# Reordered side-step schedule on all engines (gating first, soma later), per-bank read-out semaphores, and a gate product split across two places

A Trainium2 kernel in raw Bass, reviewed for correctness before it was run.

## The reference

~~~python
import numpy as np
import jax
import jax.numpy as jnp
def _softmax(x, axis=-1):
    return jax.nn.softmax(x, axis=axis)
def _gelu(x):
    return jax.nn.gelu(x, approximate=True)
def _silu(x):
    return jax.nn.silu(x)
def _sigmoid(x):
    return jax.nn.sigmoid(x)
def _layernorm(x, axis=-1, eps=1e-05):
    m = jnp.mean(x, axis=axis, keepdims=True)
    v = jnp.var(x, axis=axis, keepdims=True)
    return (x - m) / jnp.sqrt(v + eps)
def _scatter_add(tgt, idx, src, axis=0):
    return tgt.at[idx].add(src)
def _segment_sum(src, seg, n):
    return jax.ops.segment_sum(src, seg, n)
kernel_name = 'mk_cond_resid_d2_seqx_r4_dbf965'
def setup_inputs(seed: int=0):
    np.random.seed(seed)
    _w = jnp.asarray
    def _rec_inputs():
        import jax
        import jax.numpy as jnp
        _rk = jax.random.key(seed)
        x = 7.22e-05 + 1 * jax.random.normal(jax.random.fold_in(_rk, 1), (8, 512, 256), jnp.float32)
        _lenS = 512 - jax.random.randint(jax.random.fold_in(_rk, 7), (8,), 0, max(1, 512 // 4) + 1, jnp.int32)
        _lenS2 = 512 - jax.random.randint(jax.random.fold_in(_rk, 8), (8,), 0, max(1, 512 // 4) + 1, jnp.int32)
        condB_tauraws = -5.74692 + 0.777674 * jax.random.normal(jax.random.fold_in(_rk, 11), (8,), jnp.float32)
        cond_256 = -0.000235209 + 0.019331 * jax.random.normal(jax.random.fold_in(_rk, 12), (8, 64), jnp.float32)
        condB_bn2 = jnp.zeros((8,), jnp.float32)
        cond_1024 = -4.10585e-05 + 0.0199478 * jax.random.normal(jax.random.fold_in(_rk, 14), (8, 256), jnp.float32)
        itok_B_0_2 = jax.random.randint(jax.random.fold_in(_rk, 15), (8,), 0, 3, jnp.int32)
        return (x, condB_tauraws, cond_256, condB_bn2, cond_1024, itok_B_0_2)
    x, condB_tauraws, cond_256, condB_bn2, cond_1024, itok_B_0_2 = _rec_inputs()
    def _L0_cond_setup():
        import jax, jax.numpy as jnp
        import numpy as np
        import math
        B, T, E, D = (4, 512, 256, 4)
        def _tau_init(t):
            a = 0.1 ** (1.0 / max(t - 1, 1))
            tt = -math.log(max(a, 1e-10))
            return math.log(math.exp(tt) - 1 + 1e-10)
        def causal_ema(b, tau_raw):
            alpha = jnp.exp(-jax.nn.softplus(tau_raw)).astype(b.dtype)
            def step(h, bt):
                h = alpha * h + bt
                return (h, h)
            h0 = jnp.zeros((b.shape[0], b.shape[2]), b.dtype)
            _, hs = jax.lax.scan(step, h0, jnp.swapaxes(b, 0, 1))
            return jnp.swapaxes(hs, 0, 1)
        key = jax.random.key(seed)
        ks = jax.random.split(key, 10)
        s = 0.02
        return {'x': jax.random.normal(ks[0], (B, T, E), jnp.float32), 'tau_ctx': jnp.float32(_tau_init(max(T // 2, 4))), 'tau_raws': jnp.array([_tau_init(max(T // 2 ** i, 2)) for i in range(D)], jnp.float32), 'Wg': jax.random.normal(ks[1], (E, 2 * E), jnp.float32) * s, 'bg': jnp.full((E,), -0.5, jnp.float32), 'Wn1': jax.random.normal(ks[2], (E // 4, E), jnp.float32) * s, 'bn1': jnp.zeros((E // 4,), jnp.float32), 'Wn2': jax.random.normal(ks[3], (D, E // 4), jnp.float32) * s, 'bn2': jnp.zeros((D,), jnp.float32), 'blend': jax.random.normal(ks[4], (D, E), jnp.float32) * s, 'Wsoma': jax.random.normal(ks[5], (E, E), jnp.float32) * s, 'bsoma': jnp.zeros((E,), jnp.float32), 'Wtemp': jax.random.normal(ks[6], (E, E), jnp.float32) * s, 'btemp': jnp.zeros((E,), jnp.float32), 'Wout': jax.random.normal(ks[7], (E, E), jnp.float32) * s, 'gamma': jnp.ones((E,), jnp.float32), 'beta': jnp.zeros((E,), jnp.float32)}
    _L0_cond_all = _L0_cond_setup()
    _L0_cond_in = {k: v for k, v in _L0_cond_all.items() if k in ('tau_ctx', 'Wg', 'bg', 'Wn1', 'bn1', 'Wsoma', 'bsoma', 'Wtemp', 'btemp', 'Wout', 'gamma', 'beta')}
    del _L0_cond_all
    def _L1_cond_setup():
        import jax, jax.numpy as jnp
        import numpy as np
        B, S, D, F, E = (8, 256, 256, 1024, 4)
        def _dense(x, wi, wo):
            return jax.nn.relu(x @ wi) @ wo
        key = jax.random.key(seed)
        ks = jax.random.split(key, 10)
        scale = 0.02
        return {'hidden_states': jax.random.normal(ks[0], (B, S, D), jnp.float32), 'type_idx': jax.random.randint(ks[1], (B,), 0, 3, jnp.int32), 'expert_wi': jax.random.normal(ks[2], (E, D, F), jnp.float32) * scale, 'expert_wo': jax.random.normal(ks[3], (E, F, D), jnp.float32) * scale, 'share_wi': jax.random.normal(ks[4], (3, D, F), jnp.float32) * scale, 'share_wo': jax.random.normal(ks[5], (3, F, D), jnp.float32) * scale, 'gate_vecs': jnp.array([[0.22, 0.22, 0.2, 0.2], [0.2, 0.22, 0.22, 0.2], [0.2, 0.2, 0.22, 0.22]], jnp.float32), 'gate_w1': jax.random.normal(ks[6], (4 * D, D), jnp.float32) * scale, 'gate_w2': jax.random.normal(ks[7], (D, 4), jnp.float32) * scale}
    _L1_cond_all = _L1_cond_setup()
    _L1_cond_in = {k: v for k, v in _L1_cond_all.items() if k in ('expert_wi', 'expert_wo', 'share_wi', 'share_wo', 'gate_vecs', 'gate_w1', 'gate_w2')}
    del _L1_cond_all
    return {'x': x, 'condB_tauraws': condB_tauraws, 'cond_256': cond_256, 'condB_bn2': condB_bn2, 'cond_1024': cond_1024, 'itok_B_0_2': itok_B_0_2, 'L0_cond_tau_ctx': _L0_cond_in['tau_ctx'], 'L0_cond_Wg': _L0_cond_in['Wg'], 'L0_cond_bg': _L0_cond_in['bg'], 'L0_cond_Wn1': _L0_cond_in['Wn1'], 'L0_cond_bn1': _L0_cond_in['bn1'], 'L0_cond_Wsoma': _L0_cond_in['Wsoma'], 'L0_cond_bsoma': _L0_cond_in['bsoma'], 'L0_cond_Wtemp': _L0_cond_in['Wtemp'], 'L0_cond_btemp': _L0_cond_in['btemp'], 'L0_cond_Wout': _L0_cond_in['Wout'], 'L0_cond_gamma': _L0_cond_in['gamma'], 'L0_cond_beta': _L0_cond_in['beta'], 'L1_cond_expert_wi': _L1_cond_in['expert_wi'], 'L1_cond_expert_wo': _L1_cond_in['expert_wo'], 'L1_cond_share_wi': _L1_cond_in['share_wi'], 'L1_cond_share_wo': _L1_cond_in['share_wo'], 'L1_cond_gate_vecs': _L1_cond_in['gate_vecs'], 'L1_cond_gate_w1': _L1_cond_in['gate_w1'], 'L1_cond_gate_w2': _L1_cond_in['gate_w2']}
def reference(x, condB_tauraws, cond_256, condB_bn2, cond_1024, itok_B_0_2, L0_cond_tau_ctx, L0_cond_Wg, L0_cond_bg, L0_cond_Wn1, L0_cond_bn1, L0_cond_Wsoma, L0_cond_bsoma, L0_cond_Wtemp, L0_cond_btemp, L0_cond_Wout, L0_cond_gamma, L0_cond_beta, L1_cond_expert_wi, L1_cond_expert_wo, L1_cond_share_wi, L1_cond_share_wo, L1_cond_gate_vecs, L1_cond_gate_w1, L1_cond_gate_w2):
    import jax
    import jax.numpy as jnp
    def _L0_cond_ref(x, tau_ctx, tau_raws, Wg, bg, Wn1, bn1, Wn2, bn2, blend, Wsoma, bsoma, Wtemp, btemp, Wout, gamma, beta):
        import jax, jax.numpy as jnp
        import numpy as np
        import math
        B, T, E, D = (4, 512, 256, 4)
        def _tau_init(t):
            a = 0.1 ** (1.0 / max(t - 1, 1))
            tt = -math.log(max(a, 1e-10))
            return math.log(math.exp(tt) - 1 + 1e-10)
        def causal_ema(b, tau_raw):
            alpha = jnp.exp(-jax.nn.softplus(tau_raw)).astype(b.dtype)
            def step(h, bt):
                h = alpha * h + bt
                return (h, h)
            h0 = jnp.zeros((b.shape[0], b.shape[2]), b.dtype)
            _, hs = jax.lax.scan(step, h0, jnp.swapaxes(b, 0, 1))
            return jnp.swapaxes(hs, 0, 1)
        ctx = causal_ema(x, tau_ctx)
        gate_in = jnp.concatenate([x, ctx], axis=-1)
        wg = jax.nn.sigmoid(jnp.einsum('btc,ec->bte', gate_in, Wg) + bg)
        gated = x * wg
        h1 = jax.nn.gelu(jnp.einsum('btc,hc->bth', x, Wn1) + bn1, approximate=False)
        mod = 0.5 + jax.nn.sigmoid(jnp.einsum('bth,dh->btd', h1, Wn2) + bn2)
        traces = jax.vmap(lambda tau, m: causal_ema(gated * m[..., None], tau))(tau_raws, jnp.moveaxis(mod, -1, 0))
        blend_w = jax.nn.softmax(blend, axis=0)
        temporal = jnp.einsum('dbtc,dc->btc', traces, blend_w)
        gate = jax.nn.sigmoid(jnp.einsum('btc,ec->bte', temporal, Wtemp) + btemp)
        soma = jax.nn.gelu(jnp.einsum('btc,ec->bte', x, Wsoma) + bsoma, approximate=False)
        out = jnp.einsum('btc,ec->bte', soma * gate, Wout)
        mu = out.mean(-1, keepdims=True)
        var = out.var(-1, keepdims=True)
        return (out - mu) / jnp.sqrt(var + 1e-05) * gamma + beta
    def _L1_cond_ref(hidden_states, type_idx, expert_wi, expert_wo, share_wi, share_wo, gate_vecs, gate_w1, gate_w2):
        import jax, jax.numpy as jnp
        import numpy as np
        B, S, D, F, E = (8, 256, 256, 1024, 4)
        def _dense(x, wi, wo):
            return jax.nn.relu(x @ wi) @ wo
        s0 = _dense(hidden_states, share_wi[0], share_wo[0])
        s1 = _dense(hidden_states, share_wi[1], share_wo[1])
        s2 = _dense(hidden_states, share_wi[2], share_wo[2])
        idx_a = type_idx
        idx_b = type_idx + 1
        out_a = jnp.einsum('bsf,bfd->bsd', jax.nn.relu(jnp.einsum('bsd,bdf->bsf', hidden_states, expert_wi[idx_a])), expert_wo[idx_a])
        out_b = jnp.einsum('bsf,bfd->bsd', jax.nn.relu(jnp.einsum('bsd,bdf->bsf', hidden_states, expert_wi[idx_b])), expert_wo[idx_b])
        p = jax.nn.softmax(gate_vecs / 0.1, axis=-1)
        wa = p[type_idx, idx_a][:, None, None]
        wb = p[type_idx, idx_b][:, None, None]
        expert_out = out_a * wa + out_b * wb
        gi = jnp.concatenate([expert_out[:, 0], s0[:, 0], s1[:, 0], s2[:, 0]], axis=-1)
        g = jax.nn.softmax(jax.nn.relu(gi @ gate_w1) @ gate_w2, axis=-1)
        out = expert_out * g[:, 0, None, None] + s0 * g[:, 1, None, None] + s1 * g[:, 2, None, None] + s2 * g[:, 3, None, None]
        return out
    x = x + _L0_cond_ref(x, L0_cond_tau_ctx, condB_tauraws, L0_cond_Wg, L0_cond_bg, L0_cond_Wn1, L0_cond_bn1, cond_256, condB_bn2, cond_1024, L0_cond_Wsoma, L0_cond_bsoma, L0_cond_Wtemp, L0_cond_btemp, L0_cond_Wout, L0_cond_gamma, L0_cond_beta)
    x = x + _L1_cond_ref(x, itok_B_0_2, L1_cond_expert_wi, L1_cond_expert_wo, L1_cond_share_wi, L1_cond_share_wo, L1_cond_gate_vecs, L1_cond_gate_w1, L1_cond_gate_w2)
    return x
_drawn_inputs = setup_inputs
def setup_inputs(seed=0):
    import zlib
    import numpy as np
    out = dict(_drawn_inputs(seed))
    spreads = {'condB_bn2': (0.0, 2.0),
     'L0_cond_bg': (-0.5, 0.6),
     'L0_cond_bn1': (0.0, 2.0),
     'L0_cond_bsoma': (0.0, 0.1),
     'L0_cond_btemp': (0.0, 0.336),
     'L0_cond_gamma': (1.0, 0.2),
     'L0_cond_beta': (0.0, 0.1)}
    factors = {'condB_tauraws': 8.0,
     'cond_256': 8.0,
     'cond_1024': 44.502,
     'L0_cond_Wn1': 8.0,
     'L1_cond_expert_wi': 4.935,
     'L1_cond_expert_wo': 4.151,
     'L1_cond_gate_vecs': 40.102,
     'L1_cond_gate_w1': 8.0,
     'L1_cond_gate_w2': 8.0}
    for name, (base, spread) in spreads.items():
        noise = np.random.default_rng([zlib.crc32(name.encode()), seed]).standard_normal(out[name].shape)
        drawn = base * np.exp(spread * noise) if base else spread * noise
        out[name] = jnp.asarray(drawn.astype(out[name].dtype))
    for name, factor in factors.items():
        out[name] = (out[name] * factor).astype(out[name].dtype)
    return out
~~~

## The kernel before

This version passed the check below.

Parts that the change does not touch are left out, as marked.

~~~python
from contextlib import ExitStack
import numpy as np
import concourse.bass as bass
from concourse import mybir
ALU = mybir.AluOpType
ACT = mybir.ActivationFunctionType
F32 = mybir.dt.float32
F32R = mybir.dt.float32r
I32 = mybir.dt.int32
AX_X = mybir.AxisListType.X
P = 128
B, T, E = 8, 512, 256
CT = E // P
D = 8
H1 = 64
F = 1024
NE = 4
NS = 3
TYPES = 3
FFNS = NS + 2
UF = F // 2
UT = UF // P
UNITS = FFNS * F // UF
TPF = F // P
SLOTS = FFNS * TPF
LAG = 2
NU = 4
TT = T // P
LN_EPS = 1e-5
W_GATE, W_SOMA, W_TEMP, W_OUT, W_N1, W_N2, W_ALL = np.cumsum(
    [0, 2 * CT * E, CT * E, CT * E, CT * E, CT * P, P]).tolist()
(C_BG, C_BSOMA, C_BTEMP, C_GAMMA, C_BETA, C_BN1, C_BN2, C_BLEND, C_TAU, C_GV, C_GW2, C_ALL) = np.cumsum(
    [0, CT, CT, CT, CT, CT, 1, 1, CT * D, D + 1, TYPES * NE, CT * 4]).tolist()
PLAN_TENSOR = {
    2: ["soma"], 3: ["gate_hidden"], 4: ["gate_logits"], 5: ["mod_hidden"], 7: ["mod"], 8: ["wgate"],
    28: ["tgate"], 31: ["out"], 34: ["turn"],
}
PLAN_SCALAR = {
    1: ["x_hi"], 3: ["soma", "ctx_hi"], 5: ["gate_exp"], 6: ["mod_hidden"], 8: ["mod"], 9: ["wgate"],
    27: ["temp_hi"], 29: ["tgate"], 30: ["sg_hi"], 33: ["ln_sqrt"], 35: ["turn"], 36: ["x2_hi"],
}
PLAN_VECTOR = {
    1: ["gate_part", "x_lo"], 2: ["ctx_scan"], 3: ["gate_spread", "ctx_lo"], 4: ["gate_max"],
    5: ["gate_soft", "mix01"], 6: ["mod_hidden_lo", "mix2"], 7: ["mix3"], 10: ["gated"],
    27: ["temp_lo"], 30: ["sg", "sg_lo"], 32: ["ln_stats"], 33: ["ln_norm"], 36: ["x2", "x2_lo"],
}
for _d in range(D):
    PLAN_VECTOR[11 + 2 * _d] = [f"ema_in{_d}"]
    PLAN_VECTOR[12 + 2 * _d] = [f"ema_out{_d}"]
PLAN_SYNC = {
    0: ["x"], 7: ["store"], 8: ["mod"], 9: ["modb0", "modb1"], 14: ["modb2"], 18: ["modb3"],
}
LAST_SLOT = 36
GATING = {"gate_hidden", "gate_logits", "gate_exp", "gate_part", "gate_spread", "gate_max", "gate_soft",
          "mix01", "mix2", "mix3", "store"}
def later(count):
    return not isinstance(count, int) or count > 0
class Period:
    def __init__(self, n, f, n_parity, f_parity, aux_before):
        self.n, self.f, self.n_parity, self.f_parity = n, f, n_parity, f_parity
        order = []
        if n is not None:
            order += ["soma"]
        if f is not None:
            order += ["gating"]
        if n is not None:
            order += ["mod", "wgate", "tgate", "out", "turn"]
        self.aux = {name: aux_before + i for i, name in enumerate(order)}
    def steps(self, plan, slot):
        for name in plan.get(slot, ()):
            if (self.f if name in GATING else self.n) is not None:
                yield name
def build(nc, x, w_ctx, params, types_row, types_all, shared_wi, shared_wo, expert_wi, expert_wo,
          gate_w1, out):
    mod_scratch = nc.dram_tensor("mod_scratch", [D, T], F32, kind="Internal").ap()
    with ExitStack() as ctx:
        def sb(name, shape, dt=F32):
            return ctx.enter_context(nc.sbuf_tensor(name, shape, dt))
        def sem(name):
            return ctx.enter_context(nc.semaphore(name))
        def sems(name, n):
            return [sem(f"{name}{i}") for i in range(n)]
        raw_wi = sb("raw_wi", [P, 2, CT * UF])
        raw_wo = sb("raw_wo", [P, 2, UT * E])
        wi_hi = sb("wi_hi", [P, 2, CT * UF], F32R)
# ... lines 86 to 91 left out
        wc_lo = sb("wc_lo", [P, W_ALL], F32R)
        gw1 = sb("gw1", [P, 8, E])
        par = sb("par", [P, C_ALL])
        types_sb = sb("types_sb", [1, B], I32)
        types_b = sb("types_b", [P, B], I32)
        types_f = sb("types_f", [P, B])
        y = sb("y", [P, 4, CT, T])
        x2 = sb("x2", [P, 2, CT, T])
        x2_hi = sb("x2_hi", [P, 2, CT, T], F32R)
        x2_lo = sb("x2_lo", [P, 2, CT, T], F32R)
        xt = sb("xt", [P, CT, T])
        xg_hi = sb("xg_hi", [P, CT, T], F32R)
# ... lines 104 to 107 left out
        temporal = sb("temporal", [P, CT, T])
        soma = sb("soma", [P, CT, T])
        gates = sb("gates", [P, CT, T])
        trace = sb("trace", [P, CT, T])
# ... lines 112 to 139 left out
        ps_up = [ctx.enter_context(nc.psum_tensor(f"ps_up{i}", [P, T], F32)) for i in range(NU)]
        ps_down = [ctx.enter_context(nc.psum_tensor(f"ps_down{i}", [P, T], F32)) for i in range(CT)]
        ps_aux = [ctx.enter_context(nc.psum_tensor(f"ps_aux{i}", [P, T], F32)) for i in range(2)]
# ... lines 143 to 211 left out
        def drive(eng, mixture, beside):
            aux_ctx, aux_both = 6, 7
            beside_all = lambda p: [beside(s, k, p) for k in range(SLOTS) for s in p_steps(p, k)]
            def p_steps(p, k):
                return list(p.steps(PLANS[eng], k))
            def run(b, parity, p, last):
                for k in range(SLOTS):
                    mixture(b, k, parity, last)
# ... lines 220 to 235 left out
        PLANS = {"sync": PLAN_SYNC, "tensor": PLAN_TENSOR, "scalar": PLAN_SCALAR, "vector": PLAN_VECTOR,
                 "gpsimd": {}}
        ENGINES = {"sync": nc.sync, "tensor": nc.tensor, "scalar": nc.scalar, "vector": nc.vector,
# ... lines 239 to 244 left out
        def _(sp):
# ... lines 246 to 256 left out
            def source(shared, experts, b, u):
# ... lines 258 to 265 left out
                return experts[bass.ds(e, 1), half].rearrange("o p f -> (o p) f")
            def mixture(b, k, parity, last):
                m = k // 4
                if k % 4 == 0 and not (last and m + 3 >= UNITS):
# ... lines 270 to 272 left out
            def beside(step, k, p):
# ... lines 274 to 279 left out
                elif step == "mod":
                    sp.wait_ge(mod_ready, n + 1)
                    sp.dma_start(mod_scratch, mod[:, :]).then_inc(mod_stored, 16)
                elif step.startswith("modb"):
                    q = int(step[-1])
                    if q == 0:
                        sp.wait_ge(mod_stored, n * 16 + 16)
                    if q >= 2:
                        sp.wait_ge(ema_in, n * (2 * D) + 4 * (q - 1))
                    sp.dma_start(modb[:, q % 2, :, :], mod_scratch[2 * q:2 * q + 2, :].partition_broadcast(P))\
                        .then_inc(modb_loaded[q % 2], 16)
                elif step == "store":
                    sp.wait_ge(mixed, f * 8 + 8)
                    row = out[f] if isinstance(f, int) else out[bass.ds(f, 1)].rearrange("o p f -> (o p) f")
                    sp.dma_start(row, x2[:, p.f_parity, :, :].rearrange("p c t -> p (c t)")).then_inc(out_stored, 16)
            sp.dma_start(par[:, :], params).then_inc(par_loaded, 16)
            sp.dma_start(y[:, :, :, :].rearrange("p i c t -> p (i c t)")[:, 0:W_ALL], w_ctx[0]).then_inc(wc_loaded, 16)
# ... lines 297 to 304 left out
            load_wo(0, 1)
            sp.dma_start(gw1[:, :, :].rearrange("p k e -> p (k e)"), gate_w1).then_inc(gw1_loaded, 16)
            next(way)
            load_wi(0, 2)
# ... lines 309 to 313 left out
        def _(pe):
            def product(ps, w_hi, w_lo, x_hi, x_lo, start, stop):
                pe.matmul(ps, w_hi, x_hi, start=start, stop=False)
                pe.matmul(ps, w_hi, x_lo, start=False, stop=False)
                return pe.matmul(ps, w_lo, x_hi, start=False, stop=stop)
            def up(b, k, parity):
                u, j = k // UT, k % UT
                if k == 0:
                    pe.wait_ge(x2_split, b + 1)
                if j == 0:
                    pe.wait_ge(wi_ready, b * UNITS + (u + 1))
                ps = ps_up[k % NU][:, :]
                for c in range(CT):
                    at = slice(c * UF + j * P, c * UF + (j + 1) * P)
                    mm = product(ps, wi_hi[:, u % 2, at], wi_lo[:, u % 2, at], x2_hi[:, parity, c, :],
                                 x2_lo[:, parity, c, :], c == 0, c == CT - 1)
                mm.then_inc(up_done, 1)
            def down(b, k):
                u, j = k // UT, k % UT
                ffn = k // TPF
                if k % TPF == 0:
                    if ffn == 0:
                        if later(b * 2):
                            pe.wait_ge(experts_ready, b * 2)
                    else:
                        pe.wait_ge(y_ready, b * 4 + ffn)
                if j == 0:
                    pe.wait_ge(wo_ready, b * UNITS + (u + 1))
                pe.wait_ge(hid_ready, b * SLOTS + (k + 1))
                for c in range(CT):
                    at = slice(j * E + c * P, j * E + (c + 1) * P)
                    mm = product(ps_down[c][:, :], wo_hi[:, u % 2, at], wo_lo[:, u % 2, at], hid_hi[:, k % NU, :],
                                 hid_lo[:, k % NU, :], k % TPF == 0, k % TPF == TPF - 1)
                mm.then_inc(down_done, 1)
            def mixture(b, k, parity, last):
                if k + LAG < SLOTS:
                    up(b, k + LAG, parity)
                elif not last:
                    up(b + 1, k + LAG - SLOTS, 1 - parity)
                down(b, k)
            def project(p, stage, first, terms):
                for m in range(CT):
                    if later(p.aux[stage]):
                        pe.wait_ge(aux_free[m], p.aux[stage])
                    for i, (w, xh, xl) in enumerate(terms):
                        at = slice(w + m * P, w + (m + 1) * P)
                        mm = product(ps_aux[m][:, :], wc_hi[:, at], wc_lo[:, at], xh, xl, i == 0, i == len(terms) - 1)
                    mm.then_inc(aux_ready[m], 1)
            def beside(step, k, p):
                n, f = p.n, p.f
                x_terms = lambda w: [(w + c * E, xg_hi[:, c, :], xg_lo[:, c, :]) for c in range(CT)]
                c_terms = lambda w: [(w + c * E, ct_hi[:, c, :], ct_lo[:, c, :]) for c in range(CT)]
                if step == "soma":
                    pe.wait_ge(x_ready, n + 1)
                    project(p, "soma", 0, x_terms(W_SOMA))
                elif step == "mod_hidden":
                    if later(p.aux["mod"]):
                        pe.wait_ge(aux_free[0], p.aux["mod"])
                    for c in range(CT):
                        at = slice(W_N1 + c * P, W_N1 + (c + 1) * P)
                        mm = product(ps_aux[0][:, :], wc_hi[:, at], wc_lo[:, at], xg_hi[:, c, :], xg_lo[:, c, :],
                                     c == 0, c == CT - 1)
                    mm.then_inc(aux_ready[0], 1)
                elif step == "mod":
                    pe.wait_ge(modh_split, n + 1)
                    if later(p.aux["mod"]):
                        pe.wait_ge(aux_free[1], p.aux["mod"])
                    at = slice(W_N2, W_N2 + P)
                    product(ps_aux[1][:, :], wc_hi[:, at], wc_lo[:, at], modh_hi[:, :], modh_lo[:, :], True, True)\
                        .then_inc(aux_ready[1], 1)
                elif step == "wgate":
                    pe.wait_ge(ctx_split, n + 1)
                    project(p, "wgate", 0, x_terms(W_GATE) + c_terms(W_GATE + CT * E))
                elif step == "tgate":
                    pe.wait_ge(temp_split, n + 1)
                    project(p, "tgate", 0, c_terms(W_TEMP))
                elif step == "out":
                    pe.wait_ge(sg_split, n + 1)
# ... lines 392 to 403 left out
                elif step == "turn":
                    pe.wait_ge(normed_ready, n + 1)
                    for c in range(CT):
                        if later(p.aux["turn"]):
                            pe.wait_ge(aux_free[c], p.aux["turn"])
                        for t in range(TT):
                            mm = pe.transpose(ps_aux[c][:, t * P:(t + 1) * P], normed[:, t, c * P:(c + 1) * P], ident[:, :])
                        mm.then_inc(aux_ready[c], 1)
                elif step == "gate_hidden":
                    pe.wait_ge(gate_part, f * 8 + 8)
                    if later(p.aux["gating"]):
                        pe.wait_ge(aux_free[0], p.aux["gating"])
                    for c in range(CT):
                        mm = pe.matmul(ps_aux[0][:, c:c + 1], gpart[:, c * P:(c + 1) * P], ones[:, 0:1],
                                       start=True, stop=True)
                    mm.then_inc(aux_ready[0], 1)
                elif step == "gate_logits":
                    pe.wait_ge(gate_spread, f * 2 + 2)
                    if later(p.aux["gating"]):
                        pe.wait_ge(aux_free[1], p.aux["gating"])
                    for c in range(CT):
                        mm = pe.matmul(ps_aux[1][:, 0:4], gspread[:, c, :], par[:, C_GW2 + 4 * c:C_GW2 + 4 * c + 4],
# ... lines 426 to 437 left out
        def _(act):
            def hi(out_ap, in_ap):
                return act.activation(out_ap, in_ap, ACT.Copy)
            def both(t):
                return t[:, :, :].rearrange("p c t -> p (c t)")
            def wi_round(b, u):
                b, u, count, buf = unit_of(b, u)
                act.wait_ge(wi_loaded[buf], b * (UNITS // 2 * 16) + 16 * (u // 2 + 1))
                if later(count * UT - UT):
                    act.wait_ge(up_done, count * UT - UT)
                hi(wi_hi[:, buf, :], raw_wi[:, buf, :]).then_inc(wi_hi_ready, 1)
            def wo_round(b, u):
                b, u, count, buf = unit_of(b, u)
                act.wait_ge(wo_loaded[buf], b * (UNITS // 2 * 16) + 16 * (u // 2 + 1))
                if later(count * UT - UT):
                    act.wait_ge(down_done, count * UT - UT)
                hi(wo_hi[:, buf, :], raw_wo[:, buf, :]).then_inc(wo_hi_ready, 1)
            def relu(b, k):
                act.wait_ge(up_done, b * SLOTS + (k + 1))
                if later(b * SLOTS + (k + 1 - NU)):
                    act.wait_ge(down_done, b * SLOTS + (k + 1 - NU))
                act.activation(hid_hi[:, k % NU, :], ps_up[k % NU][:, :], ACT.Relu).then_inc(hid_hi_ready, 1)
            def read_out(b, ffn, b_known):
                act.wait_ge(down_done, b * SLOTS + (ffn + 1) * TPF)
                if ffn == 0:
                    if later(b * 8):
                        act.wait_ge(mixed, b * 8)
                if ffn == NS:
                    act.wait_ge(wa_ready, b + 1)
                for c in range(CT):
                    scale = wa_now[:, 0:1] if ffn == NS else 1.0
                    last = act.activation(y[:, (ffn + 1) % (NS + 1), c, :], ps_down[c][:, :], ACT.Copy, scale=scale)
                last.then_inc(y_ready, 1)
            def mixture(b, k, parity, last):
                if k % TPF == 0 and k > 0:
                    read_out(b, k // TPF - 1, None)
                if k + LAG < SLOTS:
                    relu(b, k + LAG)
                elif not last:
                    relu(b + 1, k + LAG - SLOTS)
                m = k // 4
                if k % 4 == 0 and not (last and m + 1 >= UNITS):
                    wo_round(b, m + 1)
                if k % 4 == 2 and not (last and m + 2 >= UNITS):
                    wi_round(b, m + 2)
            def beside(step, k, p):
                n, f = p.n, p.f
                if step == "x_hi":
                    act.wait_ge(x_loaded, n * 16 + 16)
                    hi(both(xg_hi), both(xt)).then_inc(x_hi_ready, 1)
                elif step == "ctx_hi":
                    act.wait_ge(ctx_ready, n * 2 + 2)
                    hi(both(ct_hi), both(ctxt)).then_inc(ctx_hi_ready, 1)
                elif step == "soma":
                    for c in range(CT):
                        act.wait_ge(aux_ready[c], p.aux["soma"] + 1)
                        act.activation(soma[:, c, :], ps_aux[c][:, :], ACT.Gelu, bias=col(C_BSOMA, c))\
                            .then_inc(aux_free[c], 1)
                elif step == "mod_hidden":
                    act.wait_ge(aux_ready[0], p.aux["mod"] + 1)
                    act.activation(modh[:, :], ps_aux[0][:, :], ACT.Gelu, bias=col(C_BN1)).then_inc(aux_free[0], 1)
                    act.wait_ge(aux_free[0], p.aux["mod"] + 1)
                    hi(modh_hi[:, :], modh[:, :]).then_inc(modh_hi_ready, 1)
                elif step == "mod":
                    act.wait_ge(aux_ready[1], p.aux["mod"] + 1)
                    act.activation(mod[:, :], ps_aux[1][0:D, :], ACT.Sigmoid, bias=par[0:D, C_BN2:C_BN2 + 1])\
                        .then_inc(aux_free[1], 1)
                    act.wait_ge(aux_free[1], p.aux["mod"] + 1)
                    act.nop().then_inc(mod_ready, 1)
                elif step in ("wgate", "tgate"):
                    bias = {"wgate": C_BG, "tgate": C_BTEMP}[step]
                    for c in range(CT):
                        act.wait_ge(aux_ready[c], p.aux[step] + 1)
                        act.activation(gates[:, c, :], ps_aux[c][:, :], ACT.Sigmoid, bias=col(bias, c))\
                            .then_inc(aux_free[c], 1)
                elif step == "temp_hi":
                    act.wait_ge(ema_sum, n * (2 * D) + 2 * D)
                    hi(both(ct_hi), both(temporal)).then_inc(temp_hi_ready, 1)
# ... lines 516 to 521 left out
                elif step == "turn":
                    if later((n - 1) * 16):
                        act.wait_ge(out_stored, (n - 1) * 16)
                    for c in range(CT):
                        act.wait_ge(aux_ready[c], p.aux["turn"] + 1)
                        act.activation(x2[:, p.n_parity, c, :], ps_aux[c][:, :], ACT.Identity, bias=col(C_BETA, c),
                                       scale=col(C_GAMMA, c)).then_inc(aux_free[c], 1)
                elif step == "x2_hi":
                    act.wait_ge(x2_ready, n * 2 + 2)
                    hi(both(x2_hi[:, p.n_parity, :, :]), both(x2[:, p.n_parity, :, :])).then_inc(x2_hi_ready, 1)
                elif step == "gate_exp":
                    act.wait_ge(aux_ready[1], p.aux["gating"] + 1)
                    act.wait_ge(gate_max, f + 1)
                    act.activation(gexp[:, :], ps_aux[1][:, 0:4], ACT.Exp, bias=gmax[:, :], accum_out=gsum[:, :])\
                        .then_inc(gate_exp, 1)
            way = drive("scalar", mixture, beside)
            act.wait_ge(wc_loaded, 16)
# ... lines 539 to 545 left out
            for t in range(TYPES):
                act.activation(pairs[:, t, :], par[:, C_GV + t * NE:C_GV + (t + 1) * NE], ACT.Exp,
                               bias=soft[:, 4 + t:5 + t], scale=10.0, accum_out=soft[:, 7 + t:8 + t])\
                    .then_inc(alpha_exp, 1)
            wi_round(0, 0)
            wo_round(0, 0)
            wi_round(0, 1)
            next(way)
            relu(0, 0)
            relu(0, 1)
            for _ in way:
                pass
        @block.vector
        def _(dve):
            def lo(out_ap, in_ap, hi_ap):
                return dve.tensor_tensor(out_ap, in_ap, f32(hi_ap), ALU.subtract)
            def both(t):
                return t[:, :, :].rearrange("p c t -> p (c t)")
            def relu_lo(b, k):
                dve.wait_ge(hid_hi_ready, b * SLOTS + (k + 1))
                dve.scalar_tensor_tensor(hid_lo[:, k % NU, :], ps_up[k % NU][:, :], 0.0, f32(hid_hi[:, k % NU, :]),
                                         ALU.max, ALU.subtract).then_inc(hid_ready, 1)
            def add_expert_b(b):
                dve.wait_ge(down_done, b * SLOTS + SLOTS)
                dve.wait_ge(y_ready, b * 4 + 4)
                for c in range(CT):
                    dve.scalar_tensor_tensor(y[:, 0, c, :], ps_down[c][:, :], wa_now[:, 1:2], y[:, 0, c, :],
                                             ALU.mult, ALU.add).then_inc(experts_ready, 1)
            def pick_weights(b):
                if later(b * 2):
                    dve.wait_ge(experts_ready, b * 2)
                source = wab[:, :, b] if isinstance(b, int) else wab[:, :, bass.ds(b, 1)].rearrange("p a o -> p (a o)")
                dve.tensor_copy(wa_now[:, :], source).then_inc(wa_ready, 1)
            def mixture(b, k, parity, last):
                if k == 0 and not (isinstance(b, int) and b == 0):
                    add_expert_b(b - 1)
                if k + LAG < SLOTS:
                    relu_lo(b, k + LAG)
                elif not last:
                    relu_lo(b + 1, k + LAG - SLOTS)
                if k == 0:
                    pick_weights(b)
            def mix(f, parity, i):
                if i == 0:
                    dve.wait_ge(gate_soft, f * 2 + 2)
                for c in range(CT):
                    if i:
                        dve.wait_ge(mixed, f * 8 + (2 * i - 1 + c))
                    dve.scalar_tensor_tensor(x2[:, parity, c, :], y[:, i, c, :], g[:, i:i + 1], x2[:, parity, c, :],
                                             ALU.mult, ALU.add).then_inc(mixed, 1)
            def beside(step, k, p):
                n, f = p.n, p.f
                if step == "x_lo":
                    dve.wait_ge(x_hi_ready, n + 1)
                    lo(both(xg_lo), both(xt), both(xg_hi)).then_inc(x_ready, 1)
                elif step == "ctx_scan":
                    for c in range(CT):
                        dve.tensor_tensor_scan(ctxt[:, c, :], alpha[:, D:D + 1].broadcast_to([P, T]), xt[:, c, :], 0.0,
                                               ALU.mult, ALU.add).then_inc(ctx_ready, 1)
                elif step == "ctx_lo":
                    dve.wait_ge(ctx_hi_ready, n + 1)
                    lo(both(ct_lo), both(ctxt), both(ct_hi)).then_inc(ctx_split, 1)
                elif step == "mod_hidden_lo":
                    dve.wait_ge(modh_hi_ready, n + 1)
                    lo(modh_lo[:, :], modh[:, :], modh_hi[:, :]).then_inc(modh_split, 1)
                elif step == "gated":
                    for c in range(CT):
                        dve.wait_ge(aux_free[c], p.aux["wgate"] + 1)
                        dve.tensor_tensor(gates[:, c, :], gates[:, c, :], xt[:, c, :], ALU.mult).then_inc(gated_ready, 1)
                elif step.startswith("ema_in"):
                    d = int(step[-1])
                    if d == 0:
                        dve.wait_ge(gated_ready, n * 2 + 2)
                    if d % 2 == 0:
                        dve.wait_ge(modb_loaded[d // 2 % 2], n * 32 + 16 * (d // 4 + 1))
                    for c in range(CT):
                        if d:
                            dve.wait_ge(ema_sum, n * (2 * D) + (2 * d - 1 + c))
                        dve.scalar_tensor_tensor(trace[:, c, :], modb[:, d // 2 % 2, d % 2, :], 0.5, gates[:, c, :],
                                                 ALU.add, ALU.mult).then_inc(ema_in, 1)
                    dve.wait_ge(ema_in, n * (2 * D) + (2 * d + 1))
                    dve.tensor_tensor_scan(trace[:, 0, :], alpha[:, d:d + 1].broadcast_to([P, T]), trace[:, 0, :], 0.0,
                                           ALU.mult, ALU.add).then_inc(ema_trace, 1)
                elif step.startswith("ema_out"):
                    d = int(step[-1])
                    dve.wait_ge(ema_in, n * (2 * D) + (2 * d + 2))
                    dve.tensor_tensor_scan(trace[:, 1, :], alpha[:, d:d + 1].broadcast_to([P, T]), trace[:, 1, :], 0.0,
                                           ALU.mult, ALU.add).then_inc(ema_trace, 1)
                    for c in range(CT):
                        dve.wait_ge(ema_trace, n * (2 * D) + (2 * d + 1 + c))
                        if d == 0:
                            last = dve.tensor_scalar(temporal[:, c, :], trace[:, c, :], blend_w[:, c, 0:1], None, ALU.mult)
                        else:
                            last = dve.scalar_tensor_tensor(temporal[:, c, :], trace[:, c, :], blend_w[:, c, d:d + 1],
                                                            temporal[:, c, :], ALU.mult, ALU.add)
                        last.then_inc(ema_sum, 1)
                elif step == "temp_lo":
                    dve.wait_ge(temp_hi_ready, n + 1)
                    lo(both(ct_lo), both(temporal), both(ct_hi)).then_inc(temp_split, 1)
                elif step == "sg":
                    for c in range(CT):
                        dve.wait_ge(aux_free[c], p.aux["tgate"] + 1)
                        dve.tensor_tensor(gates[:, c, :], gates[:, c, :], soma[:, c, :], ALU.mult).then_inc(sg_ready, 1)
                elif step == "sg_lo":
                    dve.wait_ge(sg_hi_ready, n + 1)
                    lo(both(xg_lo), both(gates), both(xg_hi)).then_inc(sg_split, 1)
                elif step == "ln_stats":
                    for t in range(TT):
                        dve.wait_ge(aux_ready[t // 2], p.aux["out"] + 1)
# ... lines 655 to 657 left out
                    for t in range(TT):
                        last = dve.bn_aggr(meanvar[:, t, :], stats[:, t, :])
                    last.then_inc(meanvar_ready, 1)
                elif step == "ln_norm":
                    dve.wait_ge(std_ready, n + 1)
                    dve.reciprocal(rstd[:, :], std[:, :]).then_inc(rstd_ready, 1)
                    dve.wait_ge(rstd_ready, n + 1)
                    for t in range(TT):
                        last = dve.tensor_scalar(normed[:, t, :], ps_aux[t // 2][:, (t % 2) * E:(t % 2 + 1) * E],
                                                 meanvar[:, t, 0:1], rstd[:, t:t + 1], ALU.subtract, ALU.mult)
                        if t % 2 == 1:
                            last.then_inc(aux_free[t // 2], 1)
                    dve.wait_ge(aux_free[1], p.aux["out"] + 1)
                    dve.nop().then_inc(normed_ready, 1)
                elif step == "x2":
                    for c in range(CT):
                        dve.wait_ge(aux_free[c], p.aux["turn"] + 1)
                        dve.tensor_tensor(x2[:, p.n_parity, c, :], x2[:, p.n_parity, c, :], xt[:, c, :], ALU.add)\
                            .then_inc(x2_ready, 1)
                elif step == "x2_lo":
                    dve.wait_ge(x2_hi_ready, n + 1)
                    lo(both(x2_lo[:, p.n_parity, :, :]), both(x2[:, p.n_parity, :, :]),
                       both(x2_hi[:, p.n_parity, :, :])).then_inc(x2_split, 1)
                elif step == "gate_part":
                    dve.wait_ge(experts_ready, f * 2 + 2)
                    for i, q in enumerate((2, 3, 4, 5, 6, 7, 0, 1)):
                        first = y[:, q // 2, q % 2, 0:1]
                        if i == 0:
                            last = dve.tensor_scalar(gpart[:, :], gw1[:, q, :], first, None, ALU.mult)
                        else:
                            dve.wait_ge(gate_part, f * 8 + i)
                            last = dve.scalar_tensor_tensor(gpart[:, :], gw1[:, q, :], first, gpart[:, :], ALU.mult, ALU.add)
                        last.then_inc(gate_part, 1)
                elif step == "gate_spread":
                    dve.wait_ge(aux_ready[0], p.aux["gating"] + 1)
                    for c in range(CT):
                        last = dve.tensor_scalar(gspread[:, c, :], ones[:, :], ps_aux[0][:, c:c + 1], 0.0, ALU.mult, ALU.max)
                        last.then_inc(gate_spread, 1)
                    dve.wait_ge(gate_spread, f * 2 + 2)
                    dve.nop().then_inc(aux_free[0], 1)
                elif step == "gate_max":
                    dve.wait_ge(aux_ready[1], p.aux["gating"] + 1)
                    dve.tensor_reduce(gmax[:, :], ps_aux[1][:, 0:4], AX_X, ALU.max, negate=True).then_inc(gate_max, 1)
                elif step == "gate_soft":
                    dve.wait_ge(gate_exp, f + 1)
                    dve.reciprocal(grec[:, :], gsum[:, :]).then_inc(gate_soft, 1)
                    dve.wait_ge(gate_soft, f * 2 + 1)
                    dve.tensor_scalar(g[:, :], gexp[:, :], grec[:, :], None, ALU.mult).then_inc(gate_soft, 1)
                    dve.wait_ge(gate_soft, f * 2 + 2)
                    dve.nop().then_inc(aux_free[1], 1)
                elif step == "mix01":
                    mix(f, p.f_parity, 0)
                    mix(f, p.f_parity, 1)
                elif step == "mix2":
                    mix(f, p.f_parity, 2)
                elif step == "mix3":
                    mix(f, p.f_parity, 3)
            done = [0]
            def step(ins):
                done[0] += 1
                ins.then_inc(consts_chain, 1)
            def sync():
                dve.wait_ge(consts_chain, done[0])
            dve.wait_ge(par_loaded, 16)
            step(dve.memset(ones[:, :], 1.0))
            step(dve.memset(eps[:, :], LN_EPS))
            step(dve.tensor_reduce(soft[:, 0:2], par[:, C_BLEND:C_BLEND + CT * D].rearrange("p (c d) -> p c d", c=CT),
                                   AX_X, ALU.max, negate=True))
            step(dve.tensor_reduce(soft[:, 10:13], par[:, C_GV:C_GV + TYPES * NE].rearrange("p (t e) -> p t e", t=TYPES),
                                   AX_X, ALU.max, negate=True))
            sync()
            step(dve.tensor_scalar(soft[:, 4:7], soft[:, 10:13], 10.0, None, ALU.mult))
            sync()
            dve.nop().then_inc(consts_ready, 1)
            dve.wait_ge(types_loaded, 32)
            step(dve.tensor_copy(types_f[:, :], types_b[:, :]))
            dve.wait_ge(alpha_exp, 1 + CT + TYPES)
            step(dve.tensor_scalar(alpha[:, :], alpha[:, :], 1.0, None, ALU.add))
            step(dve.reciprocal(soft[:, 10:15], soft[:, 2:4] if False else soft[:, 2:7]))
            sync()
            step(dve.reciprocal(alpha[:, :], alpha[:, :]))
            for c in range(CT):
                step(dve.tensor_scalar(blend_w[:, c, :], blend_w[:, c, :], soft[:, 10 + c:11 + c], None, ALU.mult))
            dve.wait_ge(wc_hi_ready, 1)
            lo(wc_lo[:, :], y[:, :, :, :].rearrange("p i c t -> p (i c t)")[:, 0:W_ALL], wc_hi[:, :])\
# ... lines 743 to 746 left out
            for t in range(TYPES):
                for s in range(2):
                    step(dve.tensor_scalar(pairs_s[:, 2 * t + s:2 * t + s + 1], pairs[:, t, t + s:t + s + 1],
                                           soft[:, 10 + t:11 + t], None, ALU.mult))
                step(dve.tensor_scalar(picks[:, t, :], types_f[:, :], float(t), None, ALU.is_equal))
            sync()
            for t in range(TYPES):
                for s in range(2):
                    if t == 0:
                        step(dve.tensor_scalar(wab[:, s, :], picks[:, t, :], pairs_s[:, s:s + 1], None, ALU.mult))
                    else:
                        step(dve.scalar_tensor_tensor(wab[:, s, :], picks[:, t, :], pairs_s[:, 2 * t + s:2 * t + s + 1],
                                                      wab[:, s, :], ALU.mult, ALU.add))
# ... lines 760 to 770 left out
        def _(pool):
# ... lines 772 to 776 left out
            def wo_rest(b, u):
                b, u, count, buf = unit_of(b, u)
                pool.wait_ge(wo_hi_ready, count + 1)
                pool.tensor_tensor(wo_lo[:, buf, :], raw_wo[:, buf, :], f32(wo_hi[:, buf, :]), ALU.subtract)\
                    .then_inc(wo_ready, 1)
            def mixture(b, k, parity, last):
                m = k // 4
                if k % 4 == 0 and not (last and m + 1 >= UNITS):
# ... lines 785 to 792 left out
def kernel(**inputs):
# ... lines 794 to 805 left out
    def every(v):
        return np.tile(v.reshape(1, -1), (P, 1))
# ... lines 808 to 834 left out
    for name, v in sent.items():
        v = np.ascontiguousarray(v)
        arrays[f"in_{name}"] = v
        args.append(nc.dram_tensor(f"in_{name}", v.shape, mybir.dt.from_np(v.dtype), kind="ExternalInput").ap())
    args.append(nc.dram_tensor("out_t", (B, P, CT * T), F32, kind="ExternalOutput").ap())
# ... lines 840 to 844 left out
~~~

## The change

The change shortens the chain beside the mixture matmuls. Gating and the modulation path run first in each period, soma moves behind the gate projection, and the EMA and normalisation steps start earlier. The shared experts' part of the gate product is computed ahead of time at slot 33 of the mixture. `y_ready` and `experts_ready` are counted per bank, and the residual is mixed in the order 1, 2, 3, 0, so that read-outs and down projections wait only for the piece they need.

~~~diff
--- before.py
+++ after.py
@@ -31,41 +31,38 @@
     [0, 2 * CT * E, CT * E, CT * E, CT * E, CT * P, P]).tolist()
 (C_BG, C_BSOMA, C_BTEMP, C_GAMMA, C_BETA, C_BN1, C_BN2, C_BLEND, C_TAU, C_GV, C_GW2, C_ALL) = np.cumsum(
     [0, CT, CT, CT, CT, CT, 1, 1, CT * D, D + 1, TYPES * NE, CT * 4]).tolist()
 PLAN_TENSOR = {
-    2: ["soma"], 3: ["gate_hidden"], 4: ["gate_logits"], 5: ["mod_hidden"], 7: ["mod"], 8: ["wgate"],
-    28: ["tgate"], 31: ["out"], 34: ["turn"],
+    1: ["gate_hidden"], 2: ["mod_hidden"], 3: ["gate_logits"], 5: ["mod"], 6: ["wgate"], 8: ["soma"],
+    26: ["tgate"], 30: ["out"], 33: ["turn"],
 }
 PLAN_SCALAR = {
-    1: ["x_hi"], 3: ["soma", "ctx_hi"], 5: ["gate_exp"], 6: ["mod_hidden"], 8: ["mod"], 9: ["wgate"],
-    27: ["temp_hi"], 29: ["tgate"], 30: ["sg_hi"], 33: ["ln_sqrt"], 35: ["turn"], 36: ["x2_hi"],
+    1: ["x_hi"], 2: ["ctx_hi"], 3: ["mod_hidden"], 4: ["gate_exp"], 6: ["mod"], 7: ["wgate"], 9: ["soma"],
+    25: ["temp_hi"], 27: ["tgate"], 29: ["sg_hi"], 32: ["ln_sqrt"], 34: ["turn"], 35: ["x2_hi"],
 }
 PLAN_VECTOR = {
-    1: ["gate_part", "x_lo"], 2: ["ctx_scan"], 3: ["gate_spread", "ctx_lo"], 4: ["gate_max"],
-    5: ["gate_soft", "mix01"], 6: ["mod_hidden_lo", "mix2"], 7: ["mix3"], 10: ["gated"],
-    27: ["temp_lo"], 30: ["sg", "sg_lo"], 32: ["ln_stats"], 33: ["ln_norm"], 36: ["x2", "x2_lo"],
+    0: ["gate_part"], 1: ["x_lo", "ctx_scan"], 2: ["gate_spread", "ctx_lo"], 4: ["mod_hidden_lo", "gate_max"],
+    5: ["gate_soft"], 6: ["mix1", "mix2"], 7: ["mix3", "mix0"], 8: ["gated"],
+    25: ["temp_lo"], 28: ["sg"], 29: ["sg_lo"], 31: ["ln_stats"], 32: ["ln_norm"], 35: ["x2", "x2_lo"],
 }
 for _d in range(D):
-    PLAN_VECTOR[11 + 2 * _d] = [f"ema_in{_d}"]
-    PLAN_VECTOR[12 + 2 * _d] = [f"ema_out{_d}"]
+    PLAN_VECTOR[9 + 2 * _d] = [f"ema_in{_d}"]
+    PLAN_VECTOR[10 + 2 * _d] = [f"ema_out{_d}"]
 PLAN_SYNC = {
-    0: ["x"], 7: ["store"], 8: ["mod"], 9: ["modb0", "modb1"], 14: ["modb2"], 18: ["modb3"],
+    0: ["x"], 6: ["mod"], 7: ["modb0", "modb1"], 8: ["store"], 12: ["modb2"], 16: ["modb3"],
 }
-LAST_SLOT = 36
+GATE_PART_SLOT = 33
+MIX_ORDER = (1, 2, 3, 0)
 GATING = {"gate_hidden", "gate_logits", "gate_exp", "gate_part", "gate_spread", "gate_max", "gate_soft",
-          "mix01", "mix2", "mix3", "store"}
+          "mix0", "mix1", "mix2", "mix3", "store"}
 def later(count):
     return not isinstance(count, int) or count > 0
 class Period:
     def __init__(self, n, f, n_parity, f_parity, aux_before):
         self.n, self.f, self.n_parity, self.f_parity = n, f, n_parity, f_parity
-        order = []
-        if n is not None:
-            order += ["soma"]
-        if f is not None:
-            order += ["gating"]
-        if n is not None:
-            order += ["mod", "wgate", "tgate", "out", "turn"]
+        gating, layer = f is not None, n is not None
+        later_uses = ["wgate", "soma", "tgate", "out", "turn"] * layer
+        order = (["gating"] * gating + ["mod"] * layer + later_uses)
         self.aux = {name: aux_before + i for i, name in enumerate(order)}
     def steps(self, plan, slot):
         for name in plan.get(slot, ()):
             if (self.f if name in GATING else self.n) is not None:
@@ -330,19 +327,17 @@
                 mm.then_inc(up_done, 1)
             def down(b, k):
                 u, j = k // UT, k % UT
                 ffn = k // TPF
-                if k % TPF == 0:
-                    if ffn == 0:
-                        if later(b * 2):
-                            pe.wait_ge(experts_ready, b * 2)
-                    else:
-                        pe.wait_ge(y_ready, b * 4 + ffn)
                 if j == 0:
                     pe.wait_ge(wo_ready, b * UNITS + (u + 1))
                 pe.wait_ge(hid_ready, b * SLOTS + (k + 1))
                 for c in range(CT):
                     at = slice(j * E + c * P, j * E + (c + 1) * P)
+                    if k % TPF == 0 and ffn == 0 and later(b * 2):
+                        pe.wait_ge(experts_ready, b * 2 - (1 - c))
+                    if k % TPF == 0 and ffn > 0:
+                        pe.wait_ge(y_ready, b * 8 + (2 * ffn - 1 + c))
                     mm = product(ps_down[c][:, :], wo_hi[:, u % 2, at], wo_lo[:, u % 2, at], hid_hi[:, k % NU, :],
                                  hid_lo[:, k % NU, :], k % TPF == 0, k % TPF == TPF - 1)
                 mm.then_inc(down_done, 1)
             def mixture(b, k, parity, last):
@@ -458,17 +453,16 @@
                     act.wait_ge(down_done, b * SLOTS + (k + 1 - NU))
                 act.activation(hid_hi[:, k % NU, :], ps_up[k % NU][:, :], ACT.Relu).then_inc(hid_hi_ready, 1)
             def read_out(b, ffn, b_known):
                 act.wait_ge(down_done, b * SLOTS + (ffn + 1) * TPF)
-                if ffn == 0:
-                    if later(b * 8):
-                        act.wait_ge(mixed, b * 8)
+                if later(b * 8):
+                    act.wait_ge(mixed, (b - 1) * 8 + (2 * ffn + 2))
                 if ffn == NS:
                     act.wait_ge(wa_ready, b + 1)
                 for c in range(CT):
                     scale = wa_now[:, 0:1] if ffn == NS else 1.0
-                    last = act.activation(y[:, (ffn + 1) % (NS + 1), c, :], ps_down[c][:, :], ACT.Copy, scale=scale)
-                last.then_inc(y_ready, 1)
+                    act.activation(y[:, (ffn + 1) % (NS + 1), c, :], ps_down[c][:, :], ACT.Copy, scale=scale)\
+                        .then_inc(y_ready, 1)
             def mixture(b, k, parity, last):
                 if k % TPF == 0 and k > 0:
                     read_out(b, k // TPF - 1, None)
                 if k + LAG < SLOTS:
@@ -566,17 +560,27 @@
                 dve.scalar_tensor_tensor(hid_lo[:, k % NU, :], ps_up[k % NU][:, :], 0.0, f32(hid_hi[:, k % NU, :]),
                                          ALU.max, ALU.subtract).then_inc(hid_ready, 1)
             def add_expert_b(b):
                 dve.wait_ge(down_done, b * SLOTS + SLOTS)
-                dve.wait_ge(y_ready, b * 4 + 4)
+                dve.wait_ge(y_ready, b * 8 + 8)
                 for c in range(CT):
                     dve.scalar_tensor_tensor(y[:, 0, c, :], ps_down[c][:, :], wa_now[:, 1:2], y[:, 0, c, :],
                                              ALU.mult, ALU.add).then_inc(experts_ready, 1)
             def pick_weights(b):
                 if later(b * 2):
                     dve.wait_ge(experts_ready, b * 2)
                 source = wab[:, :, b] if isinstance(b, int) else wab[:, :, bass.ds(b, 1)].rearrange("p a o -> p (a o)")
                 dve.tensor_copy(wa_now[:, :], source).then_inc(wa_ready, 1)
+            def shared_gate_part(b):
+                dve.wait_ge(y_ready, b * 8 + 6)
+                for i, q in enumerate((2, 3, 4, 5, 6, 7)):
+                    first = y[:, q // 2, q % 2, 0:1]
+                    if i == 0:
+                        last = dve.tensor_scalar(gpart[:, :], gw1[:, q, :], first, None, ALU.mult)
+                    else:
+                        dve.wait_ge(gate_part, b * 8 + i)
+                        last = dve.scalar_tensor_tensor(gpart[:, :], gw1[:, q, :], first, gpart[:, :], ALU.mult, ALU.add)
+                    last.then_inc(gate_part, 1)
             def mixture(b, k, parity, last):
                 if k == 0 and not (isinstance(b, int) and b == 0):
                     add_expert_b(b - 1)
                 if k + LAG < SLOTS:
@@ -584,14 +588,17 @@
                 elif not last:
                     relu_lo(b + 1, k + LAG - SLOTS)
                 if k == 0:
                     pick_weights(b)
+                if k == GATE_PART_SLOT:
+                    shared_gate_part(b)
             def mix(f, parity, i):
-                if i == 0:
+                at = MIX_ORDER.index(i)
+                if at == 0:
                     dve.wait_ge(gate_soft, f * 2 + 2)
                 for c in range(CT):
-                    if i:
-                        dve.wait_ge(mixed, f * 8 + (2 * i - 1 + c))
+                    if at:
+                        dve.wait_ge(mixed, f * 8 + (2 * at - 1 + c))
                     dve.scalar_tensor_tensor(x2[:, parity, c, :], y[:, i, c, :], g[:, i:i + 1], x2[:, parity, c, :],
                                              ALU.mult, ALU.add).then_inc(mixed, 1)
             def beside(step, k, p):
                 n, f = p.n, p.f
@@ -679,16 +686,12 @@
                     lo(both(x2_lo[:, p.n_parity, :, :]), both(x2[:, p.n_parity, :, :]),
                        both(x2_hi[:, p.n_parity, :, :])).then_inc(x2_split, 1)
                 elif step == "gate_part":
                     dve.wait_ge(experts_ready, f * 2 + 2)
-                    for i, q in enumerate((2, 3, 4, 5, 6, 7, 0, 1)):
-                        first = y[:, q // 2, q % 2, 0:1]
-                        if i == 0:
-                            last = dve.tensor_scalar(gpart[:, :], gw1[:, q, :], first, None, ALU.mult)
-                        else:
-                            dve.wait_ge(gate_part, f * 8 + i)
-                            last = dve.scalar_tensor_tensor(gpart[:, :], gw1[:, q, :], first, gpart[:, :], ALU.mult, ALU.add)
-                        last.then_inc(gate_part, 1)
+                    for i, q in ((6, 0), (7, 1)):
+                        dve.wait_ge(gate_part, f * 8 + i)
+                        dve.scalar_tensor_tensor(gpart[:, :], gw1[:, q, :], y[:, 0, q, 0:1], gpart[:, :], ALU.mult,
+                                                 ALU.add).then_inc(gate_part, 1)
                 elif step == "gate_spread":
                     dve.wait_ge(aux_ready[0], p.aux["gating"] + 1)
                     for c in range(CT):
                         last = dve.tensor_scalar(gspread[:, c, :], ones[:, :], ps_aux[0][:, c:c + 1], 0.0, ALU.mult, ALU.max)
@@ -704,15 +707,10 @@
                     dve.wait_ge(gate_soft, f * 2 + 1)
                     dve.tensor_scalar(g[:, :], gexp[:, :], grec[:, :], None, ALU.mult).then_inc(gate_soft, 1)
                     dve.wait_ge(gate_soft, f * 2 + 2)
                     dve.nop().then_inc(aux_free[1], 1)
-                elif step == "mix01":
-                    mix(f, p.f_parity, 0)
-                    mix(f, p.f_parity, 1)
-                elif step == "mix2":
-                    mix(f, p.f_parity, 2)
-                elif step == "mix3":
-                    mix(f, p.f_parity, 3)
+                elif step in ("mix0", "mix1", "mix2", "mix3"):
+                    mix(f, p.f_parity, int(step[-1]))
             done = [0]
             def step(ins):
                 done[0] += 1
                 ins.then_inc(consts_chain, 1)
~~~

## The check

The check is the build for the chip, then a run in the instruction-level simulator with its race detector on. The run must end, and the outputs must be finite and agree with the reference within bounds. The ways it can end:

A. it passes
B. a data race: two accesses to the same memory (SBUF, PSUM or DRAM) that nothing orders, a PSUM bank conflict among them
C. a semaphore race: a wait that different increments can meet, or an increment or clear that is not ordered with a wait and can change what the wait sees
D. deadlock or hang: instructions wait on each other for ever, whether the build finds the cycle, the simulator stops, or the run times out
E. NaN or inf turns up in an output or on the way
F. wrong values: finite, but they differ from the reference by more than the check allows
G. a read of memory that was never written or still holds another tile's data, or an access out of bounds
H. the build refuses the kernel: no space, an operand or instruction that the hardware rules do not allow, or a check of the builder such as low-precision accumulation
I. the chip stops the program with an error

## The review, before the run

**Per-bank down waits.** `read_out` now increments `y_ready` for each `c`, giving 8 per batch. `down` waits for `b * 8 + (2 * ffn - 1 + c)`: 1 and 2 for ffn 1, 7 and 8 for ffn 4. Each is the increment made by the read of that bank. For ffn 0 the wait is `experts_ready` at 2b-1 and 2b, matching `add_expert_b(b - 1)`, which itself waits for `b * 8 + 8`. Safe.

**y reuse.** `MIX_ORDER = (1, 2, 3, 0)` makes `mixed` reach 2, 4, 6 and 8 after y1, y2, y3 and y0. `read_out` ffn 0..3 writes y1, y2, y3, y0 and waits for `(b-1)*8 + (2*ffn+2)`. Inside `mix` the waits `2*at-1+c` name the previous write of the same half of x2. Safe.

**gpart.** `shared_gate_part(b)` gives counts 1 to 6 and `gate_part` gives 7 and 8. `gate_hidden` waits for `f * 8 + 8`. The overwrite at slot 33 follows VectorE's own `aux_ready[0]` wait in `gate_spread` for batch b-1, so TensorE has finished reading. Safe.

**Aux banks.** Both banks see gating, mod, wgate, soma, tgate, out, turn, the same order as `Period.aux`. Each use is written after `aux_free` and read after `aux_ready`. Safe.

**Deadlock.** Tracing slots 0 to 9 and 24 to 36, every wait points to an earlier slot, or to work issued earlier in the same slot. For example, `mod` on TensorE in slot 5 needs `gate_soft` on VectorE in slot 5, which needs `gate_exp` on ScalarE in slot 4. `modb2` at 12 needs `ema_in1` at 11. No cycle found.

**Operands moved with the schedule.** The xg_hi/xg_lo pair is written by `x_hi` (ScalarE) and `x_lo` (VectorE). `x_lo` signals with `.then_inc(x_ready, 1)`. On TensorE the only visible wait for it is in soma: `pe.wait_ge(x_ready, n + 1)`.

In the old plan soma stood in slot 2, ahead of `mod_hidden` in slot 5 and `wgate` in slot 8, so one wait covered all three. In the new plan `mod_hidden` is in slot 2 and soma in slot 8. The body of `mod_hidden` is unchanged: it waits only `if later(p.aux["mod"]): pe.wait_ge(aux_free[0], p.aux["mod"])`, then multiplies `xg_hi[:, c, :]` and `xg_lo[:, c, :]`.

- Steady state, f present: `aux["mod"]` is gating + 1. That `aux_free[0]` increment comes from VectorE's `gate_spread` in slot 2, behind `x_lo` in slot 1, so order holds by accident.
- First layer, n = 0, f None: `order` starts with mod, so `aux["mod"]` is 0, `later(0)` is false, and there is no wait at all. Any weight wait in the omitted TensorE preamble says nothing about x.
- n = 1, f None: `aux["mod"]` is 6, met by ScalarE's `turn` of n = 0. ScalarE issues `x_hi` for n = 1 only after that, so nothing orders it before the matmul.

In the n = 0 case x is loaded after the context weights, two rounds of expert weights and `gw1`. ScalarE also runs three weight rounds before `x_hi`. TensorE probably reads xg_hi and xg_lo while they are unwritten, and `x_hi` and `x_lo` then write the same bytes with no edge to that read. This is an unordered read and write on SBUF whichever goes first. NaN from the unwritten bytes is the side symptom, and it could be reported first if the simulator stops on it at the matmul.

`wgate` in slot 6 waits for `ctx_split`. VectorE sends that after `x_lo`, so it is covered.

**Build and numerics.** No shapes or dtypes change, and the new order of sums is harmless. Removing `LAST_SLOT` is harmless if no omitted line uses it. The `gw1` load must be awaited before slot 33 of batch 0; the omitted VectorE preamble presumably does this.

Least trust: `mod_hidden` on TensorE in the two periods without gating.

A 4%, B 67%, C 2%, D 3%, E 10%, F 3%, G 9%, H 1%, I 1%

Forecast: B

## The result

The version read memory that it had not written, or went out of bounds.

~~~text
RuntimeError: Attempt to read data for sbuf tensor xg_hi (id: 26) accessed memory that's uninitialized
~~~

## The repair

A later version passed the same check. Against the failing version:

~~~diff
--- before.py
+++ after.py
@@ -353,21 +353,21 @@
                     for i, (w, xh, xl) in enumerate(terms):
                         at = slice(w + m * P, w + (m + 1) * P)
                         mm = product(ps_aux[m][:, :], wc_hi[:, at], wc_lo[:, at], xh, xl, i == 0, i == len(terms) - 1)
                     mm.then_inc(aux_ready[m], 1)
             def beside(step, k, p):
                 n, f = p.n, p.f
                 x_terms = lambda w: [(w + c * E, xg_hi[:, c, :], xg_lo[:, c, :]) for c in range(CT)]
                 c_terms = lambda w: [(w + c * E, ct_hi[:, c, :], ct_lo[:, c, :]) for c in range(CT)]
                 if step == "soma":
-                    pe.wait_ge(x_ready, n + 1)
                     project(p, "soma", 0, x_terms(W_SOMA))
                 elif step == "mod_hidden":
+                    pe.wait_ge(x_ready, n + 1)
                     if later(p.aux["mod"]):
                         pe.wait_ge(aux_free[0], p.aux["mod"])
                     for c in range(CT):
                         at = slice(W_N1 + c * P, W_N1 + (c + 1) * P)
                         mm = product(ps_aux[0][:, :], wc_hi[:, at], wc_lo[:, at], xg_hi[:, c, :], xg_lo[:, c, :],
                                      c == 0, c == CT - 1)
                     mm.then_inc(aux_ready[0], 1)
                 elif step == "mod":
                     pe.wait_ge(modh_split, n + 1)
~~~

## Why

`xg_hi` and `xg_lo` hold the two halves of the split input. ScalarE writes the first with `hi(both(xg_hi), both(xt)).then_inc(x_hi_ready, 1)`. VectorE waits for `x_hi_ready`, writes the second and signals `.then_inc(x_ready, 1)`. A wait for `x_ready` at `n + 1` therefore covers both halves.

On TensorE, the only visible wait for that semaphore is `pe.wait_ge(x_ready, n + 1)`, and it stands inside the `soma` step. Before the change `PLAN_TENSOR` had `soma` in slot 2, `mod_hidden` in slot 5 and `wgate` in slot 8. TensorE passed the wait first, and `mod_hidden` relied on program order.

The change puts `mod_hidden` in slot 2, `wgate` in slot 6 and `soma` in slot 8. The wait moved with `soma`, so the first consumer of x now runs ahead of it. The body of `mod_hidden` did not change. Its one guard is `if later(p.aux["mod"]):` followed by a wait on `aux_free[0]`, which protects the PSUM bank and not x.

In a period with n = 0 and no f, `order` begins with `mod`, so `aux["mod"]` is `aux_before`. If that starts at 0, `later(0)` is false and no wait is issued at all. TensorE then reaches `product`, whose first instruction is `pe.matmul(ps, w_hi, x_hi, start=start, stop=False)`, and this reads `xg_hi`. Meanwhile `x_hi` on ScalarE waits for `x_loaded` and comes after three weight rounds in that engine's order. The matmul ran first, on bytes that nothing had written. The simulator refused the read, and its message names `xg_hi`.

The message names no instruction, but the other readers of `xg_hi` that the printed code shows or implies close the gap:
- `x_lo` waits for `x_hi_ready`, and `sg_lo` waits for `sg_hi_ready`.
- `wgate` waits for `ctx_split`, which VectorE raises after `x_lo`.
- `soma` carries the `x_ready` wait.
- `out`, whose body is left out, waits for `sg_split`, which VectorE raises in `sg_lo`.

That leaves `mod_hidden`. "Uninitialized" also fits only the first layer, because by the next one `x_hi` has already written the buffer.

The repair adds `pe.wait_ge(x_ready, n + 1)` at the top of `mod_hidden`. This is a real cure, since the matmul now waits on a semaphore raised after both writes. Removing the line from `soma` is tidying: both steps run whenever n is present, and TensorE passes slot 2 before slot 8. It plays no part in the cure. Nothing else differs, so the per-bank `y_ready` counts, the mix order and the split gate product are not the cause.

Some things stay open. The lines that build each `Period` are left out, so `aux_before` = 0 for the first one is inferred. A later layer without gating could have met old bytes from the previous layer rather than unwritten ones. No run shows that case, because the failing run stopped at the first read (not run).

## On a chip

Yes, in all likelihood. Going by the code, nothing shown holds TensorE until x is split, so the first layer's modulation product would use whatever SBUF held or a half-written buffer, and the outputs that depend on it would be wrong with nothing shown to raise an error. The architecture overview in the Trainium skill states that engines run in parallel and that access to shared memory without a semaphore is a real hazard; no chip run is shown.

## The review in hindsight

The review found the cause: `x_ready` waited for only in `soma`, `mod_hidden` moved ahead of it, and no wait at all when `aux["mod"]` is 0. It then chose B and gave G 9%.

The step that went wrong is the ranking in "NaN from the unwritten bytes is the side symptom". The unordered read and write named just before it is real, and the review allowed that the symptom "could be reported first if the simulator stops on it at the matmul". It still put the race report well ahead of a complaint about the read itself.

The review had already worked out the order. x is loaded late, ScalarE runs three weight rounds before `x_hi`, and TensorE "probably reads xg_hi and xg_lo while they are unwritten". In the first period `xg_hi` has no earlier writer than `x_hi`, and the first matmul in `product` reads exactly that buffer. With the reader ahead of the buffer's first writer, the read fails at once. The conflicting write has not yet happened, so no pair of executed accesses exists to report. That reasoning leads to G.

## What to carry to other kernels

When steps on an engine are reordered, list which semaphore waits sit inside each step and which later steps rely on them through program order. Check that, on each engine and in each kind of period, the first consumer in the new order waits for the shared data or runs behind such a wait. Check the first trip separately, because guards such as `later(...)` can vanish there and buffers may not have been written yet. If the missing edge lets a reader run before the buffer's first writer, expect this simulator to report an unwritten read before a race, as it did here.
